# A change to a kernel

A Trainium2 kernel in raw Bass. Each change is traced through the code before it is run; then its result is given, and at the end why.

## The inputs

The reference program's inputs, by name, type and shape:

~~~text
x: float32 [1, 128, 256]
ctx_1024: float32 [1, 12544, 256]
mask_BxS2_ff1: float32 [1, 12544]
mask_BxSxS2_bk0: bool [1, 128, 12544]
L0_xattn_gamma_x: float32 [256]
L0_xattn_beta_x: float32 [256]
L0_xattn_gamma_l: float32 [256]
L0_xattn_beta_l: float32 [256]
L0_xattn_Wq: float32 [256, 512]
L0_xattn_Wkv: float32 [256, 1024]
L0_xattn_Wo: float32 [512, 256]
L0_attn_W_in: float32 [1024, 256]
L0_attn_conv_w: float32 [512, 1, 4]
L0_attn_conv_b: float32 [512]
L0_attn_A_log: float32 [512, 16]
L0_attn_D: float32 [512]
L0_attn_W_out: float32 [256, 512]
L0_ffn_shared_w1: float32 [256, 1024]
L0_ffn_shared_b1: float32 [1024]
L0_ffn_shared_w2: float32 [1024, 256]
L0_ffn_shared_b2: float32 [256]
L0_ffn_router_w: float32 [256, 8]
L0_ffn_router_b: float32 [8]
L0_ffn_exp_w1: float32 [8, 256, 1024]
L0_ffn_exp_b1: float32 [8, 1024]
L0_ffn_exp_w2: float32 [8, 1024, 256]
L0_ffn_exp_b2: float32 [8, 256]
L1_xattn_wq: float32 [256, 256]
L1_xattn_bq: float32 [256]
L1_xattn_wk: float32 [256, 256]
L1_xattn_bk: float32 [256]
L1_xattn_wv: float32 [256, 256]
L1_xattn_bv: float32 [256]
L1_attn_time_mix_k: float32 [1, 1, 256]
L1_attn_time_mix_v: float32 [1, 1, 256]
L1_attn_time_mix_r: float32 [1, 1, 256]
L1_attn_time_mix_g: float32 [1, 1, 256]
L1_attn_time_decay: float32 [16]
L1_attn_time_faaaa: float32 [16]
L1_attn_W_r: float32 [256, 256]
L1_attn_W_k: float32 [256, 256]
L1_attn_W_v: float32 [256, 256]
L1_attn_W_g: float32 [256, 256]
L1_attn_W_o: float32 [256, 256]
L1_attn_ln_w: float32 [256]
L1_attn_ln_b: float32 [256]
L1_ffn_W1: float32 [8, 256, 1024]
L1_ffn_b1: float32 [8, 1024]
L1_ffn_W2: float32 [8, 1024, 256]
L1_ffn_b2: float32 [8, 256]
L1_ffn_Wr: float32 [256, 8]
L1_ffn_br: float32 [8]
L2_xattn_ln_g: float32 [256]
L2_xattn_ln_b: float32 [256]
L2_xattn_w_in: float32 [1024, 256]
L2_xattn_wp_w1: float32 [128, 256]
L2_xattn_wp_b1: float32 [128]
L2_xattn_wp_ln_g: float32 [128]
L2_xattn_wp_ln_b: float32 [128]
L2_xattn_wp_w2: float32 [3, 128]
L2_xattn_wp_b2: float32 [3]
L2_xattn_w_out: float32 [256, 1024]
L2_xattn_b_out: float32 [256]
L2_attn_W_in: float32 [256, 1024]
L2_attn_W_conv: float32 [512, 1, 4]
L2_attn_b_conv: float32 [512]
L2_attn_W_xproj: float32 [512, 48]
L2_attn_W_dt: float32 [16, 512]
L2_attn_b_dt: float32 [512]
L2_attn_A_log: float32 [512, 16]
L2_attn_D: float32 [512]
L2_attn_W_out: float32 [512, 256]
L2_ffn_w1: float32 [256, 128]
L2_ffn_b1: float32 [128]
L2_ffn_w2: float32 [128, 8]
L2_ffn_b2: float32 [8]
L2_ffn_expert_W: float32 [8, 256, 256]
L2_ffn_expert_b: float32 [8, 256]
L3_attn_Wq: float32 [256, 256]
L3_attn_bq: float32 [256]
L3_attn_Wk: float32 [256, 256]
L3_attn_bk: float32 [256]
L3_attn_Wv: float32 [256, 256]
L3_attn_bv: float32 [256]
L3_ffn_W1: float32 [8, 256, 1024]
L3_ffn_b1: float32 [8, 1024]
L3_ffn_W2: float32 [8, 1024, 256]
L3_ffn_b2: float32 [8, 256]
~~~

## The kernel

This version passes the check below. Parts that the changes do not touch are left out, as marked.

~~~python
from contextlib import ExitStack
import numpy as np
import concourse.bass as bass
from concourse import mybir
P = 128
DIM = 256
DC = DIM // P
BANK = 512
EPS = 1e-5
ALU = mybir.AluOpType
ACT = mybir.ActivationFunctionType
AX = mybir.AxisListType
# ... lines 13 to 15 left out
MAX_CHUNK = 448
TILES = 7
# ... lines 18 to 29 left out
class Stage:
    def __init__(self, nc, name):
        self.nc, self.name = nc, name
        self.memory, self.sems, self.unstarted = ExitStack(), {}, []
# ... lines 34 to 36 left out
    def sb(self, name, shape, dt=F32):
        return self.memory.enter_context(self.nc.sbuf_tensor(f"{self.name}_{name}", shape, dt))
    def psum(self, name, banks=1):
        shape = [P, BANK] if banks == 1 else [P, banks, BANK]
        return self.memory.enter_context(self.nc.psum_tensor(f"{self.name}_{name}", shape, F32))
    def sem(self, name):
        if name not in self.sems:
            self.sems[name] = self.memory.enter_context(self.nc.semaphore(f"{self.name}_{name}"))
        return self.sems[name]
    def counted(self, name):
        if name not in self.sems:
            self.unstarted.append(self.sem(name))
        return self.sems[name]
# ... lines 50 to 59 left out
    S.unstarted = []
def after(eng, sem, n):
    eng.wait_ge(sem, n + 1)
class Link:
    def __init__(self, eng, sem):
        self.eng, self.sem, self.n = eng, sem, 0
# ... lines 66 to 69 left out
class Loads:
    def __init__(self, sem):
        self.sem, self.total = sem, 0
# ... lines 73 to 75 left out
def run_ahead(eng, steps, first, both, second, started=False):
# ... lines 77 to 83 left out
def norm_vector(dve, link, S, tag, x, xn, w, rows=P):
# ... lines 85 to 92 left out
def norm_scalar(act, S, tag, w, rows=P):
    act.wait_ge(S.sem(tag + "_var"), 1)
    act.activation(w[:rows, 9:10], w[:rows, 8:9], ACT.Sqrt).then_inc(S.sem(tag + "_std"), 1)
def turn_tensor(pe, S, tag, xn, ps, ident, ready=None):
    pe.wait_ge(S.sem(ready or tag + "_xn"), 1)
    for c in range(DC):
        last = pe.transpose(ps[:, c * P:(c + 1) * P], xn[:, c * P:(c + 1) * P], ident[:, :])
    last.then_inc(S.sem(tag + "_turned"), 1)
def turn_vector(dve, S, tag, xT, ps):
    dve.wait_ge(S.sem(tag + "_turned"), 1)
    dve.tensor_copy(xT[:, :, :], ps[:, 0:DIM].rearrange("p (c t) -> p c t", c=DC)).then_inc(
        S.sem(tag + "_xT"), 1)
    dve.wait_ge(S.sem(tag + "_xT"), 1)
def by_rows(w):
    return w.rearrange("(c p) n -> p c n", p=P)
def column(v):
    return v.rearrange("(c p) -> p c", p=P)
# ... lines 110 to 124 left out
    act.activation(probs, probs, ACT.Exp, accum_out=w[:, 1:2]).then_inc(S.sem(tag + "_exp"), 1)
class ExpertWeights:
    def __init__(self, nc, name, pairs, depth=4, small=()):
        self.S, self.pairs, self.depth = Stage(nc, name + "w"), pairs, depth
        self.small, self.loads = {}, Loads(self.S.sem("small"))
        for key, shape, parts in small:
            self.small[key] = (self.S.sb(key, shape), parts)
        self.w1 = [self.S.sb(f"w1_{k}", [P, DC, 1024]) for k in range(depth)]
        self.w2 = [self.S.sb(f"w2_{k}", [P, 8, DIM]) for k in range(depth)]
    def load(self, sp, e):
        S, k = self.S, e % self.depth
        first, second = self.pairs[e]
# ... lines 137 to 143 left out
        for buffer, parts in self.small.values():
# ... lines 145 to 158 left out
        S, k, last = self.S, e % self.depth, None
# ... lines 160 to 168 left out
        S, last = self.S, None
# ... lines 170 to 176 left out
        S, k, last = self.S, e % self.depth, None
# ... lines 178 to 185 left out
class AheadWeights:
    def __init__(self, nc, name, parts):
        self.S = Stage(nc, name)
        self.buffers = [(self.S.sb(key, shape), pieces) for key, shape, pieces in parts]
        self.loads = Loads(self.S.sem("loads"))
# ... lines 191 to 197 left out
        eng.wait_ge(self.S.sem("loads"), self.loads.total)
    def close(self):
        self.S.__exit__(None, None, None)
def l3_attn(nc, A, R):
    H, HD = 16, 16
    R.experts = ExpertWeights(nc, "l3f", [(A["L3_ffn_W1"][e], A["L3_ffn_W2"][e]) for e in range(8)], small=[
        ("b1r", [64, P], [(slice(0, 64), A["L3_ffn_b1"].rearrange("e (f p) -> (e f) p", p=P))]),
        ("b2", [8, DIM], [(slice(0, 8), A["L3_ffn_b2"])])])
    with Stage(nc, "l3a") as S:
        w, bias = R.ahead.tensors()
        xn, xT, nw = S.sb("xn", [P, DIM]), S.sb("xT", [P, DC, P]), S.sb("nw", [P, 16])
        qkv = S.sb("qkv", [P, 3 * DIM])
        qk, s, e, top = S.sb("qk", [P, DIM]), S.sb("s", [P, H]), S.sb("e", [P, H]), S.sb("top", [P, H])
        pt, pqk, pv = S.psum("pt"), S.psum("pqk"), S.psum("pv")
# ... lines 212 to 269 left out
        pt, pm = S.psum("pt"), S.psum("pm")
        ph = [S.psum(f"ph{b}", 2) for b in range(2)]
        py = [S.psum(f"py{b}") for b in range(2)]
# ... lines 273 to 340 left out
    X.S.__exit__(None, None, None)
    R.ahead.close()
# ... lines 343 to 359 stand in the diff
    def load(self, sp, m):
# ... lines 361 to 382 stand in the diff
        act.activation(self.gap[:, at], self.spread[:, at], ACT.Sqrt).then_inc(self.sem("root"), 1)
    def reciprocal(self, dve, k):
        at = self.pieces[k]
        dve.wait_ge(self.sem("root"), k + 1)
        dve.reciprocal(self.R.rs[:, at], self.gap[:, at]).then_inc(self.sem("columns"), 1)
    def turn(self, pe, k):
        at = self.pieces[k]
        pe.wait_ge(self.sem("columns"), k + 1)
        pe.transpose(self.bank[0:at.stop - at.start, k * P:(k + 1) * P], self.R.rs[:, at], self.R.ident[:, :]).then_inc(
# ... lines 392 to 396 left out
    def store(self, sp, k):
        at = self.pieces[k]
# ... lines 399 to 411 stand in the diff
    HEADS = 4
    with ExitStack() as mem:
        def sb(name, shape, dt=F32):
            return mem.enter_context(nc.sbuf_tensor(f"{S.name}_max_{name}", shape, dt))
        def ps(name, banks=1):
# ... lines 417 to 425 stand in the diff
        kb = [sb(f"kb{b}", [P, 4, MAX_CHUNK], BF16) for b in range(2)]
        near = [sb(f"near{p}", [P, HEADS, MAX_CHUNK], BF16) for p in range(2)]
        running = [sb(f"running{p}", [P, HEADS, MAX_CHUNK], BF16) for p in range(2)]
# ... lines 429 to 431 left out
        sem = lambda n: S.counted("max_" + n)
        number = lambda b, i: 2 * i + b
# ... lines 434 to 455 stand in the diff
                        after(sp, sem(f"differences{p}"), number(b, i) + 1)
                        after(sp, sem(f"sums{p}"), number(b, i) + 1)
                    sp.sem_inc(S.sem("max_begun"), 1)
                    sp.dma_start(kt_dram[n].squeeze(0), kf[b][:, :, :]).then_inc(sem(f"spilled{b}"), 16)
# ... lines 460 to 469 stand in the diff
                    for b in range(2):
                        load_next(b, i)
# ... lines 472 to 474 left out
                chunks.load(sp, 0, 0)
# ... lines 476 to 485 left out
            def _(dve):
                dve.wait_ge(S.sem("max_started"), 3)
                def scale(b, i):
                    after(dve, sem(f"raw{b}"), (i + 1) * 32)
                    dve.tensor_tensor(xin[b][:, :, :], raw[b][:, :, :],
                                      rs[b][:, :].unsqueeze(1).broadcast_to([P, DC, MAX_CHUNK]), ALU.mult).then_inc(
                        sem(f"scaled{b}"), 1)
                def rotate(b, i, p):
                    n = 2 * number(b, i) + p
                    if p == 0:
                        after(dve, sem(f"cs{b}"), (i + 1) * 32)
                    after(dve, sem(f"differences{p}"), number(b, i))
                    after(dve, sem(f"sums{p}"), number(b, i))
# ... lines 499 to 519 left out
                def both(ahead, now, to_come=None):
# ... lines 521 to 539 left out
                for p in range(2):
                    after(dve, sem(f"folded{p}"), 2 * steps + 1 + p)
                    dve.tensor_reduce(top[:, HEADS * p:HEADS * (p + 1)], running[p][:, :, :], AX.X, ALU.max).then_inc(
                        S.sem("top"), 1)
                dve.wait_ge(S.sem("top"), 2)
                dve.tensor_tensor(top[:, :], top[:, :], seed[:, :], ALU.max).then_inc(S.sem("top"), 1)
                dve.wait_ge(S.sem("top"), 3)
            @block.scalar
            def _(act):
                def other_keys(b, i, c):
                    if c == 0:
                        after(act, sem(f"k1_spilled{b}"), i * 16)
                    after(act, sem("k1_proj"), DC * number(b, i) + c + 1)
                    act.activation(k1[b][:, c, :], p1[:, 0:MAX_CHUNK], ACT.Identity,
                                   bias=bias1[:, c:c + 1]).then_inc(sem("k1_read"), 1)
                def round_keys(b, i, p):
                    after(act, sem(f"scored{b}"), 2 * i)
                    after(act, sem(f"differences{p}"), number(b, i) + 1)
# ... lines 558 to 570 left out
                def both(ahead, now):
# ... lines 572 to 583 left out
            def _(pe):
# ... lines 585 to 615 left out
                def both(ahead, now):
# ... lines 617 to 672 left out
class QueryRows:
    def __init__(self, nc, S, mem, rows, qT, copies):
        self.S, self.rows, self.qT, self.copies = S, rows, qT, copies
        self.scratch = nc.dram_tensor(f"{S.name}_q_parts", (3 * DC, P, P), BF16, kind="Internal").ap()
        self.rest = mem.enter_context(nc.sbuf_tensor(f"{S.name}_q_rest", [P, DC * P], F32))
        self.parts = mem.enter_context(nc.sbuf_tensor(f"{S.name}_q_parts_sb", [P, 3, DC * P], BF16))
    def gpsimd(self, pool):
        link = Link(pool, self.S.sem("q_link"))
# ... lines 681 to 700 left out
class KeyChunks:
    def __init__(self, nc, S, A, R, mem, heads, kc, kt_src, v_src, project, masks):
        def sb(name, shape, dt=F32):
            return mem.enter_context(nc.sbuf_tensor(f"{S.name}_att_{name}", shape, dt))
        self.S, self.masks, self.wide = S, masks, heads == 8
        if self.wide:
            self.kt_src = kt_src.rearrange("(a p) (j g d) (n k) -> n a g d (p j) k", a=2, g=2, d=32, k=CHUNK)
        else:
            self.kt_src = kt_src.rearrange("c p (n k) -> n c p k", k=CHUNK)
        self.v_src = v_src.rearrange("c p (n k) -> n p c k", k=CHUNK) if project else v_src.rearrange(
            "(n t p) d -> n p t d", t=TILES, p=P)
        self.kt = [sb(f"kt{b}", [P, kc, CHUNK]) if self.wide else sb(f"kt{b}", [STACK + 3, 16, CHUNK], BF16)
                   for b in range(2)]
        self.kt_count = 16 * 4 if self.wide else 16 * len(PARTS_OF_K)
        self.vin = [sb(f"vin{b}", [P, DC, CHUNK] if project else [P, TILES, DIM]) for b in range(2)]
        if masks == "query_key":
            self.mq = [sb(f"mq{b}", [P, CHUNK], U8) for b in range(2)]
            self.mask_src = A["mask_qk"].rearrange("q (n k) -> n q k", k=CHUNK)
    def load(self, sp, b, i):
        sem = lambda n: self.S.counted("att_" + n)
# ... lines 721 to 728 left out
def attend(nc, S, R, heads, per_chunk, q, chunks, w_v, bias_v, top, masks, O, sums, last_tile=None, side=None):
# ... lines 730 to 734 left out
    mem = ExitStack()
    project = w_v is not None
    kt, vin, kt_count = chunks.kt, chunks.vin, chunks.kt_count
    with mem:
        def sb(name, shape, dt=F32):
            return mem.enter_context(nc.sbuf_tensor(f"{S.name}_att_{name}", shape, dt))
# ... lines 741 to 744 left out
        pt = [sb(f"pt{b}", [P, 8, P]) for b in range(2)]
        zl, zr = sb("zl", [P, P]), sb("zr", [P, BANK])
        first_exp = sb("first_exp", [P, 1])
        if project:
            rs = sb("rs", [P, 2 * TILES])
# ... lines 750 to 759 left out
        sem = lambda n: S.counted("att_" + n)
# ... lines 761 to 776 left out
        with nc.Block() as block:
# ... lines 778 to 803 left out
            def _(dve):
# ... lines 805 to 821 left out
                def subtract(i, t):
# ... lines 823 to 860 left out
                        dve.tensor_copy(rs[:, :], R.rs[:, bass.ds(i * per_body, per_body)]).then_inc(sem("rs"), 1)
                        after(dve, sem("rs"), i + 1)
# ... lines 863 to 1019 left out
class SplitKeys:
    def __init__(self, nc, S, A, R, mem, src=None, halves=False, spare=None):
        def sb(name, shape, dt=F32):
            return mem.enter_context(nc.sbuf_tensor(f"{S.name}_side_{name}", shape, dt))
        self.S, self.per_chunk = S, 2 if halves else 1
        if spare is None:
            self.xin, self.rest = sb("xin", [P, DC, CHUNK]), sb("rest", [P, DC, CHUNK])
            self.kp = [sb(f"kp{b}", [P, 3, DC, CHUNK], BF16) for b in range(self.per_chunk)]
        else:
            self.xin, self.rest, part = spare.room_for_splitting()
            self.kp = [part]
        self.kf = self.xin
        self.src = (A["ctxT"].rearrange("(c p) k -> c p k", p=P) if src is None else src).rearrange(
            "c p (n k) -> n p c k", k=CHUNK)
        self.dst = R.KS.rearrange("c p (n k) -> n p c k", k=CHUNK)
    def sem(self, n):
        return self.S.counted("side_" + n)
# ... lines 1037 to 1046 left out
    def parts(self, b):
# ... lines 1048 to 1069 left out
    def low_half(self, dve, i, b, c):
        after(dve, self.sem("middle"), 2 * (2 * i + b) + c + 1)
        parts = self.parts(b)
        dve.tensor_tensor(parts[:, 2, c, :], self.rest[:, c, :], parts[:, 1, c, :], ALU.subtract).then_inc(
            self.sem("low"), 1)
    def subtract(self, pool, i, b):
        m = 2 * i + b
        parts = self.parts(b)
# ... lines 1078 to 1087 left out
class FirstChunk:
    def __init__(self, sb):
        stack = sb("first_kt", [P, 16 * CHUNK], BF16)
        self.kt = stack[0:STACK + 3].rearrange("p (h k) -> p h k", h=16)
        self.stack = stack
        self.high = sb("first_high", [P, DC, CHUNK], BF16)
        self.vin, self.mrow = sb("first_vin", [P, DC * CHUNK]), sb("first_mrow", [P, CHUNK])
# ... lines 1095 to 1099 left out
class Heads16:
    def __init__(self, nc, S, A, R, masks):
        self.nc, self.S, self.A, self.R, self.keyed = nc, S, A, R, masks == "key"
        first = R.first
        self.high, self.kt = [first.high], [first.kt]
        if self.keyed:
            self.vin = [first.vin[:, :].rearrange("p (c k) -> p c k", c=DC)]
            self.mrow = [first.mrow]
            self.mask_src = R.mask_bias.rearrange("o (n k) -> n o k", k=CHUNK)
        else:
            self.vin = [first.vin[:, :].rearrange("p (t d) -> p t d", t=TILES)]
            self.mask_src = A["mask_qk"].rearrange("q (n k) -> n q k", k=CHUNK)
        self.high_src = R.KS[0:DC].rearrange("c p (n k) -> n p c k", k=CHUNK)
        self.stack_src = R.KS.rearrange("c p (n k) -> n c p k", k=CHUNK)
        self.v_src = A["ctxT"].rearrange("(c p) (n k) -> n p c k", p=P, k=CHUNK) if self.keyed else A["ctx"].rearrange(
            "(n t p) d -> n p t d", t=TILES, p=P)
    def allocate(self, mem, q_rows, proj):
        nc, S = self.nc, self.S
        def sb(name, shape, dt=F32):
            return mem.enter_context(nc.sbuf_tensor(f"{S.name}_{name}", shape, dt))
# ... lines 1120 to 1131 left out
    def sem(self, n):
        return self.S.counted("fl_" + n)
    def load_high(self, sp, i, b):
        src, sem = self.high_src[bass.ds(i * 2 + b, 1)].squeeze(0), self.sem(f"high{b}")
# ... lines 1136 to 1160 left out
    def run(self, lead, q, qb, qb_turned, O, bias):
        nc, S, R, keyed, sem, q_rows = self.nc, self.S, self.R, self.keyed, self.sem, self.q_rows
# ... lines 1163 to 1167 left out
        mem = ExitStack()
# ... lines 1169 to 1198 left out
        first = 2 if keyed else 1
# ... lines 1200 to 1205 left out
        with mem:
            def sb(name, shape, dt=F32):
                return mem.enter_context(nc.sbuf_tensor(f"{S.name}_{name}", shape, dt))
            v = [sb(f"v{b}", [P, TILES, H, 17]) for b in range(2)]
            pt = [sb(f"prob{u}", [P, 4, P]) for u in range(4)]
            junk = [sb(f"junk{n}", [P, 2, SPLIT], BF16) for n in range(2)]
            top = [sb(f"top{b}", [P, H]) for b in range(2)]
            gap, fac, F = sb("gap", [P, H]), sb("fac", [P, H, 32]), sb("F", [P, BANK])
            topT, parts = sb("topT", [H, P]), sb("top_parts", [H, 3, P], BF16)
# ... lines 1215 to 1221 left out
            with nc.Block() as block:
# ... lines 1223 to 1277 left out
                                after(dve, sem("gap"), m - 1)
# ... lines 1279 to 1287 left out
                        def link(ins):
                            nonlocal k
                            k += 1
                            ins.then_inc(sem("split_link"), 1)
                            after(dve, sem("split_link"), m * 5 + k)
# ... lines 1293 to 1322 left out
                                    sem("gap"), 1)
# ... lines 1324 to 1345 left out
                def _(act):
# ... lines 1347 to 1349 left out
                    def quad(i, b, n, at):
# ... lines 1351 to 1355 left out
                        if keyed:
                            act.sem_inc(S.sem("exps_begun"), 1)
                            ins = act.activation(into, scores, ACT.Exp,
                                                 bias=R.mask_col[:, bass.ds(m * TILES + n // 4, 1)])
# ... lines 1360 to 1380 left out
                                after(act, sem("gap"), m + 1)
# ... lines 1382 to 1544 left out
def l3_xattn(nc, A, R):
    H = 16
    R.ahead = AheadWeights(nc, "l3aw", [
        ("w", [P, DC, 3 * DIM], [((slice(None), slice(None), slice(n * DIM, (n + 1) * DIM)), by_rows(A[f"L3_attn_{name}"]))
                                 for n, name in enumerate(("Wq", "Wk", "Wv"))]),
        ("bias", [P, 3 * DIM], [((slice(None), slice(n * DIM, (n + 1) * DIM)), A[f"L3_attn_{name}"].partition_broadcast(P))
                                for n, name in enumerate(("bq", "bk", "bv"))])])
    with R.heads_last.S as S:
        xn, nw = S.sb("xn", [P, DIM]), S.sb("nw", [P, 16])
        qb = [S.sb(f"qb{c}", [P, 8, P], BF16) for c in range(DC)]
        qb_turned = [S.sb(f"qb_turned{c}", [P, 8, P], BF16) for c in range(DC)]
        hm = S.sb("hm", [P, 8])
        R.ident16 = S.sb("ident16", [P, P], BF16)
# ... lines 1558 to 1602 left out
def turned_queries(act, S, qb, qb_turned):
    act.wait_ge(S.sem("masked_q"), 2)
    act.activation(qb_turned[1][0:64, :, :], qb[1][64:P, :, :], ACT.Copy).then_inc(S.sem("queries_last"), 1)
    act.activation(qb_turned[1][64:P, :, :], qb[1][0:64, :, :], ACT.Copy).then_inc(S.sem("queries_last"), 1)
# ... lines 1607 to 1614 left out
def l1_xattn(nc, A, R):
    H = 16
    R.folded = FoldedKeys(nc, A, R.first.vin)
    R.early = DecayWeights(nc, A)
    with R.heads.S as S:
        xn, xT, nw = S.sb("xn", [P, DIM]), S.sb("xT", [P, DC, P]), S.sb("nw", [P, 16])
        qb = [S.sb(f"qb{c}", [P, 8, P], BF16) for c in range(DC)]
# ... lines 1622 to 1632 left out
        pt, pq, _ = heads.ring
        loads = Loads(S.sem("loads"))
        class Lead:
            def __init__(self):
                self.late = Loads(S.sem("late_loads"))
# ... lines 1638 to 1657 left out
            def vector(self, dve):
# ... lines 1659 to 1661 left out
                dve.wait_ge(S.sem("loads"), loads.total)
# ... lines 1663 to 1667 left out
                masked_queries(dve, S, qT, qb, qb_turned, hm)
            def tensor(self, pe):
                turn_tensor(pe, S, "n", xn, pt, R.ident)
                pe.wait_ge(S.sem("n_xT"), 1)
                pe.wait_ge(S.sem("loads"), loads.total)
# ... lines 1673 to 1677 left out
        heads.run(Lead(), q, qb, qb_turned, O, bv)
def l0_xattn(nc, A, R):
    H, HD, KC = 8, 64, 4
    INNER = H * HD
    R.ahead = AheadWeights(nc, "l0aw", [("w_in", [P, DC, 1024], [(slice(None), by_rows(A["L0_attn_W_in"]))])])
    with Stage(nc, "l0x") as S:
        q = S.sb("q", [P, KC, P])
        qb = S.sb("qb", [P, KC, P], BF16)
        top = S.sb("top", [P, H])
        wk, wv = S.sb("wk", [P, DC, INNER]), S.sb("wv", [P, DC, INNER])
        bias_k, bias_v = S.sb("bias_k", [P, KC]), S.sb("bias_v", [P, INNER])
        kl, vl = S.sb("kl", [P, KC, P]), S.sb("vl", [P, H, HD])
# ... lines 1690 to 1695 stand in the diff
            xn, nw, nw2 = sb("xn", [P, DIM]), sb("nw", [P, 16]), sb("nw2", [P, 16])
            ln, lT = sb("ln", [P, DIM]), sb("lT", [P, DC, P])
            wq = sb("wq", [P, DC, INNER])
            gl, bl = sb("gl", [P, DIM]), sb("bl", [P, DIM])
            gx, bx = sb("gx", [P, DC]), sb("bx", [P, DC])
            bxb = sb("bxb", [P, DC, P])
            pt, pq, pk, pv = [mem.enter_context(nc.psum_tensor(f"l0x_p{n}", [P, BANK], F32)) for n in range(4)]
            pbk, pbv = pt, pq
# ... lines 1704 to 1710 stand in the diff
                @block.sync
                def _(sp):
                    keys.load(sp, 0)
# ... lines 1714 to 1716 left out
                    sp.dma_start(wk[:, :, :], by_rows(A["L0_xattn_Wk"])).then_inc(S.sem("wk"), 16)
                    keys.load(sp, 3)
                    sp.dma_start(wv[:, :, :], by_rows(A["L0_xattn_Wv"])).then_inc(S.sem("wv"), 16)
                    for m in range(keys.DEPTH, M):
                        keys.load(sp, m)
                        if m == 7:
                            sp.dma_start(mask[:, :], A["mask_row"]).then_inc(S.sem("masks"), 16)
                            sp.dma_start(R.mask_col[:, :], A["mask_turned"]).then_inc(S.sem("masks"), 16)
# ... lines 1725 to 1734 stand in the diff
                @block.scalar
                def _(act):
# ... lines 1737 to 1761 stand in the diff
                    norm_vector(dve, link, S, "n", R.x[:, :], xn[:, :], nw)
                    norm_vector(dve, link, S, "m", xn[:, :], ln[:, :], nw2)
# ... lines 1764 to 1778 stand in the diff
                            for c in range(DC):
                                dve.scalar_tensor_tensor(wk[:, c, :], wk[:, c, :], gx[:, c:c + 1], pmk[:, :], ALU.mult,
                                                         ALU.subtract)
                                dve.scalar_tensor_tensor(wv[:, c, :], wv[:, c, :], gx[:, c:c + 1], pmv[:, :], ALU.mult,
                                                         ALU.subtract)
                        if m == 8:
                            dve.wait_ge(S.sem("latent_scores"), 1)
                            for hh in range(4):
                                dve.tensor_reduce(ltop[:, hh:H:4],
                                                  lscores[hh][:, 0:2 * P].rearrange("q (p k) -> q p k", p=2), AX.X,
                                                  ALU.max)
                        if m + 1 == keys.EARLY:
                            keys.variance(dve, key_link, 0)
                        if m == keys.EARLY:
                            keys.reciprocal(dve, 0)
                        if m == keys.EARLY + 1:
                            keys.copy(dve, 0)
                    keys.variance(dve, key_link, 1)
# ... lines 1797 to 1799 left out
                def _(pe):
# ... lines 1801 to 1808 left out
                    pe.wait_ge(S.sem("wk"), 16)
# ... lines 1810 to 1817 left out
                    pe.wait_ge(S.sem("spread"), 2)
# ... lines 1819 to 1823 left out
                    for o in range(KC):
                        for c in range(DC):
                            pe.matmul(pbk[:, o:o + 1], wk[:, c, o * P:(o + 1) * P], bx[:, c:c + 1],
# ... lines 1827 to 1832 left out
                    for p in range(2):
                        for ab in range(2):
                            for hh in range(4):
                                rows = slice(32 * hh, 32 * hh + 32)
                                last = pe.matmul(lscores[hh][:, p * P:(p + 1) * P], qb[rows, 2 * ab + p, :],
# ... lines 1838 to 1846 left out
                        link(pool.tensor_scalar(terms[:, :], terms[:, :], -1.0, 1.0, ALU.mult, ALU.add))
                        link(pool.tensor_scalar(terms[:, :], terms[:, :], -10000.0, None, ALU.mult))
                    pool.sem_inc(S.sem("mask_made"), 1)
# ... lines 1850 to 1856 stand in the diff
        with ExitStack() as mem:
            def sb(name, shape, dt=F32):
                return mem.enter_context(nc.sbuf_tensor(f"l0x_{name}", shape, dt))
# ... lines 1860 to 1865 left out
            with nc.Block() as block:
# ... lines 1867 to 1871 left out
                def _(dve):
                    link = Link(dve, S.sem("finish_link"))
                    dve.memset(ones[:, :], 1.0).then_inc(S.sem("ones"), 1)
                    dve.wait_ge(S.sem("totals"), 1)
                    for n in range(2):
                        link(dve.reciprocal(rec[:, 4 * n:4 * n + 4, :], pr[n][:, :].rearrange("p (h q) -> p h q", h=4)))
                    for g in range(2):
                        rows = slice(64 * g, 64 * g + 64)
# ... lines 1880 to 1886 left out
                def _(pe):
# ... lines 1888 to 1891 left out
                    last.then_inc(S.sem("totals"), 1)
# ... lines 1893 to 1905 left out
def l2_xattn(nc, A, R):
# ... lines 1907 to 1912 left out
    w, bias = folded.w, folded.bias
    with Stage(nc, "l2x") as S:
# ... lines 1915 to 1919 left out
        cs, dec, gT = S.sb("cs", [P, H]), S.sb("dec", [P, H]), S.sb("gT", [P, 2, H])
# ... lines 1921 to 1928 left out
        rows = S.sb("rows", [H, DIM])
        small, late = Loads(S.sem("small_loads")), Loads(S.sem("late_loads"))
        with ExitStack() as mem:
            def sb(name, shape, dt=F32):
                return mem.enter_context(nc.sbuf_tensor(f"l2x_{name}", shape, dt))
# ... lines 1934 to 1954 left out
            rs = sb("rs", [P, 2 * TILES])
# ... lines 1956 to 2031 left out
                        dve.tensor_copy(rs[:, :], R.rs[:, bass.ds(i * 2 * TILES, 2 * TILES)]).then_inc(S.counted("rs"), 1)
# ... lines 2033 to 2098 left out
                        S.sem("M"), 1)
# ... lines 2100 to 2184 left out
                            pe.wait_ge(folded.S.sem("first"), 16)
# ... lines 2186 to 2270 left out
                    pe.wait_ge(S.sem("M"), 1)
# ... lines 2272 to 2313 left out
INNER, STATES, TAPS = 512, 16, 4
# ... lines 2315 to 2317 left out
        last = dve.tensor_scalar(xc[:, c, :], pad[:, c, 0:P], taps[:, c, 0:1], None, ALU.mult)
# ... lines 2319 to 2325 left out
        last = dve.tensor_scalar(xc[:, c, :], xc[:, c, :], bias[:, c:c + 1], None, ALU.add)
# ... lines 2327 to 2342 left out
def mamba(nc, A, R, name, weights, selective, experts=None):
# ... lines 2344 to 2364 left out
        pt, pi, pg, po = S.psum("pt"), S.psum("pi"), S.psum("pg"), S.psum("po")
        pd, py = S.psum("pd"), S.psum("py")
        loads = Loads(S.sem("loads"))
# ... lines 2368 to 2396 left out
                dve.wait_ge(S.sem("loads"), loads.total)
# ... lines 2398 to 2464 left out
                act.wait_ge(S.sem("loads"), loads.total)
# ... lines 2466 to 2488 left out
                pe.wait_ge(S.sem("loads"), loads.total)
# ... lines 2490 to 2511 left out
    R.experts = ExpertWeights(nc, "l0f", [(A["L0_ffn_shared_w1"], A["L0_ffn_shared_w2"])] + [
        (A["L0_ffn_exp_w1"][e], A["L0_ffn_exp_w2"][e]) for e in range(8)], small=[
        ("b1r", [72, P], [(slice(0, 64), A["L0_ffn_exp_b1"].rearrange("e (f p) -> (e f) p", p=P)),
                          (slice(64, 72), A["L0_ffn_shared_b1"].rearrange("(f p) -> f p", p=P))]),
        ("b2", [8, DIM], [(slice(0, 8), A["L0_ffn_exp_b2"])]),
        ("b2s", [P, DIM], [(slice(0, P), A["L0_ffn_shared_b2"].partition_broadcast(P))]),
# ... lines 2518 to 2522 left out
    R.ahead = AheadWeights(nc, "l2aw", [("w_in", [P, DC, 1024], [(slice(None), by_rows(A["L2_attn_W_in"]))])])
# ... lines 2524 to 2527 left out
class DecayWeights:
    def __init__(self, nc, A):
        self.S, self.A, self.H = Stage(nc, "l1a"), A, 16
        S = self.S
        self.w = S.sb("w", [P, 5, DC, DIM])
        self.mixc, self.omm = S.sb("mixc", [P, 4, DC]), S.sb("omm", [P, 4, DC])
        self.td, self.u = S.sb("td", [P, self.H]), S.sb("u", [P, self.H])
        self.lnw, self.lnb = S.sb("lnw", [P, DIM]), S.sb("lnb", [P, DIM])
        self.lag, self.later, self.hm = S.sb("lag", [P, P]), S.sb("later", [P, P]), S.sb("hm", [P, 8])
        self.wm, self.att = S.sb("wm", [P, self.H, P]), S.sb("att", [P, self.H, P])
        self.decay_loads, self.loads = Loads(S.sem("decay_loads")), Loads(S.sem("loads"))
    def load_decays(self, sp):
        A, loads = self.A, self.decay_loads
# ... lines 2541 to 2545 left out
        A, loads = self.A, self.loads
# ... lines 2547 to 2555 left out
        S = self.S
# ... lines 2557 to 2563 left out
        S = self.S
# ... lines 2565 to 2567 left out
        S, H = self.S, self.H
        link = Link(pool, S.sem("decay_link"))
# ... lines 2570 to 2576 left out
        pool.wait_ge(S.sem("loads"), self.loads.total)
# ... lines 2578 to 2806 left out
    def __init__(self, nc, A, room):
        self.S, self.A = Stage(nc, "l2w"), A
        self.mean, self.gb = room[:, 0:self.W], room[:, self.W:self.W + DIM].rearrange("p (c t) -> p c t", c=DC)
        S = self.S
        self.w = S.sb("w", [P, DC, self.W])
        self.g, self.b = S.sb("g", [P, DC]), S.sb("b", [P, DC])
        self.bias, self.bb = S.sb("bias", [P, self.W]), S.sb("bb", [P, DC, P])
        self.first = S.sb("first", [P, DC, CHUNK])
        self.loads = Loads(S.sem("loads"))
# ... lines 2816 to 3075 left out
        def sb(name, shape, dt=F32):
            return memory.enter_context(nc.sbuf_tensor(name, shape, dt))
# ... lines 3078 to 3136 left out
~~~

## The check

Each version is built for the chip and then run in the instruction-level simulator with its race detector on. The run must end, and the outputs must be finite and agree with the reference within bounds. A version can fail by a data race, a semaphore race, a deadlock, NaN or inf, wrong values, a read of memory that it has not written, or a refusal by the build. The simulator fills memory that was never written with NaN and refuses most reads of bytes that still belong to an earlier tile. The race detector takes semaphore waits and drains, with what follows from them, as order. Queue order serves between TensorE's matmuls and transposes, except in the row-tile case below; on another engine it does not order a compute instruction's write after an earlier compute instruction's read, whatever the distance. It also counts as data races, when nothing orders them, two engines on one PSUM bank and 32-partition quadrant, reads included; two matmuls from different row tiles of one tiling mode into one bank and quadrant; and two Pool instructions in which different Q7 cores both read or both write the same 16 partitions, the cores being counted from each operand's start partition. A wait on an engine's compute instruction covers its earlier compute instructions. Most reads of SBUF or PSUM bytes last written under another tensor's name are refused, padding included.

## Change 1, to the kernel above

~~~diff
--- before.py
+++ after.py
@@ -343,17 +343,22 @@
 class KeyStats:
     DEPTH = 4
     EARLY = 10
-    def __init__(self, nc, S, A, R, mem):
+    BY_SCALAR = 2
+    SCALAR_FROM = 5
+    def __init__(self, nc, S, A, R, mem, rows):
         def sb(name, shape, dt=F32):
             return mem.enter_context(nc.sbuf_tensor(f"{S.name}_stats_{name}", shape, dt))
+        self.total, self.minus = [sb(n, [P, R.keys // P]) for n in ("total", "minus")]
+        self.junk = [sb(f"junk{t}", [P, DIM]) for t in range(self.BY_SCALAR)]
         self.S, self.R, self.M = S, R, R.keys // CHUNK
         self.src = A["ctx"].rearrange("(n t p) d -> n p t d", t=TILES, p=P)
         n, early = R.keys // P, self.EARLY * TILES
         self.pieces = [slice(0, early), slice(early, n)]
+        self.parts = [((0, self.SCALAR_FROM), (self.SCALAR_FROM, self.EARLY)), ((self.EARLY, self.M),)]
         self.raw = [sb(f"raw{b}", [P, TILES, DIM]) for b in range(self.DEPTH)]
         self.st = sb("st", [P, n, 6])
         self.spread, self.gap = sb("spread", [P, n]), sb("gap", [P, n])
-        self.rows = [sb(f"rows{k}", [P, P]) for k in range(2)]
+        self.rows = rows
         self.bank = mem.enter_context(nc.psum_tensor(f"{S.name}_stats_bank", [P, BANK], F32))
     def sem(self, n):
         return self.S.sem("stats_" + n)
@@ -361,22 +366,51 @@
         b = m % self.DEPTH
         if m >= self.DEPTH:
             sp.wait_ge(self.sem("read"), m - self.DEPTH + 1)
+            if self.by_scalar(m - self.DEPTH):
+                sp.wait_ge(self.sem("squared"), m - self.DEPTH - self.SCALAR_FROM + 1)
         sp.dma_start(self.raw[b][:, :, :], self.src[m]).then_inc(self.sem(f"raw{b}"), 16)
     def stats(self, dve, m):
         b = m % self.DEPTH
         dve.wait_ge(self.sem(f"raw{b}"), 16 * (m // self.DEPTH + 1))
-        for t in range(TILES):
+        for t in range(self.by_scalar(m), TILES):
             last = dve.bn_stats(self.st[:, m * TILES + t, :], self.raw[b][:, t, :])
         last.then_inc(self.sem("read"), 1)
+    def by_scalar(self, m):
+        return self.BY_SCALAR if m >= self.SCALAR_FROM else 0
+    def squares_about_mean(self, act, m):
+        b, first = m % self.DEPTH, m * TILES
+        both = slice(first, first + self.BY_SCALAR)
+        act.wait_ge(self.sem(f"raw{b}"), 16 * (m // self.DEPTH + 1))
+        if m > self.SCALAR_FROM:
+            act.wait_ge(self.sem("squared"), m - self.SCALAR_FROM)
+        for t in range(self.BY_SCALAR):
+            last = act.activation(self.junk[t][:, :], self.raw[b][:, t, :], ACT.Identity,
+                                  accum_out=self.total[:, first + t:first + t + 1])
+        last.then_inc(self.sem("totals"), 1)
+        act.wait_ge(self.sem("totals"), m - self.SCALAR_FROM + 1)
+        act.activation(self.minus[:, both], self.total[:, both], ACT.Copy, scale=-1.0 / DIM).then_inc(self.sem("minus"), 1)
+        act.wait_ge(self.sem("minus"), m - self.SCALAR_FROM + 1)
+        for t in range(self.BY_SCALAR):
+            last = act.activation(self.junk[t][:, :], self.raw[b][:, t, :], ACT.Square,
+                                  bias=self.minus[:, first + t:first + t + 1],
+                                  accum_out=self.spread[:, first + t:first + t + 1])
+        last.then_inc(self.sem("squared"), 1)
     def variance(self, dve, link, k):
         at = self.pieces[k]
-        st, spread, gap = self.st[:, at, :], self.spread[:, at], self.gap[:, at]
-        dve.wait_ge(self.sem("read"), at.stop // TILES)
-        link(dve.tensor_tensor(gap, st[:, :, 1], st[:, :, 4], ALU.subtract))
-        link(dve.tensor_tensor(spread, st[:, :, 2], st[:, :, 5], ALU.add))
-        link(dve.tensor_tensor(gap, gap, gap, ALU.mult))
-        link(dve.scalar_tensor_tensor(spread, gap, DIM / 4, spread, ALU.mult, ALU.add))
-        dve.tensor_scalar(spread, spread, 1.0 / DIM, EPS, ALU.mult, ALU.add).then_inc(self.sem("variance"), 1)
+        last = at.stop // TILES
+        dve.wait_ge(self.sem("read"), last)
+        for first, stop in self.parts[k]:
+            view = lambda ap: ap[:, first * TILES:stop * TILES].rearrange(
+                "p (m t) -> p m t", t=TILES)[:, :, self.by_scalar(first):]
+            column = lambda n: view(self.st[:, :, n])
+            spread, gap = view(self.spread), view(self.gap)
+            link(dve.tensor_tensor(gap, column(1), column(4), ALU.subtract))
+            link(dve.tensor_tensor(spread, column(2), column(5), ALU.add))
+            link(dve.tensor_tensor(gap, gap, gap, ALU.mult))
+            link(dve.scalar_tensor_tensor(spread, gap, DIM / 4, spread, ALU.mult, ALU.add))
+        dve.wait_ge(self.sem("squared"), last - self.SCALAR_FROM)
+        dve.tensor_scalar(self.spread[:, at], self.spread[:, at], 1.0 / DIM, EPS, ALU.mult, ALU.add).then_inc(
+            self.sem("variance"), 1)
     def root(self, act, k):
         at = self.pieces[k]
         act.wait_ge(self.sem("variance"), k + 1)
@@ -399,13 +433,31 @@
         sp.wait_ge(self.sem("copied"), k + 1)
         sp.dma_start(self.R.rs_row.rearrange("o (t p) -> (o t) p", p=P)[at], self.rows[k][0:at.stop - at.start, :]).then_inc(
             self.sem(f"stored{k}"), 16)
-def rotated_keys(nc, S, A, R, qb, w_k, bias_k, other, top, chunks, seed):
+class KeyPassLoads:
+    def __init__(self, nc, S, A, R):
+        self.S = S
+        self.raw_src = A["ctxT"].rearrange("(c p) (n k) -> n p c k", p=P, k=MAX_CHUNK)
+        self.rs_src = R.rs_row.rearrange("o (n k) -> (o n) k", k=MAX_CHUNK)
+        self.turn_src = [A[n].rearrange("p (n k) -> n p k", k=MAX_CHUNK) for n in ("c_cos", "c_sin")]
+        self.raw = [S.sb(f"max_raw{b}", [P, DC, MAX_CHUNK]) for b in range(2)]
+        self.rows = [S.sb(f"stats_rows{k}", [P, P]) for k in range(2)]
+        self.rs = [S.sb(f"max_rs{b}", [P, MAX_CHUNK]) for b in range(2)]
+        self.cs = [S.sb(f"max_cs{b}", [P, 2, MAX_CHUNK]) for b in range(2)]
+    def sem(self, n):
+        return self.S.counted("max_" + n)
+    def keys(self, sp, b, i):
+        sp.dma_start(self.raw[b][:, :, :], self.raw_src[bass.ds(2 * i + b, 1)].squeeze(0)).then_inc(self.sem(f"raw{b}"), 16)
+    def factors(self, sp, b, i):
+        sp.dma_start(self.rs[b][:, :], self.rs_src[bass.ds(2 * i + b, 1)].broadcast_to([P, MAX_CHUNK])).then_inc(
+            self.sem(f"raw{b}"), 16)
+    def turns(self, sp, b, i):
+        for n in range(2):
+            sp.dma_start(self.cs[b][:, n, :], self.turn_src[n][bass.ds(2 * i + b, 1)].squeeze(0)).then_inc(
+                self.sem(f"cs{b}"), 16)
+def rotated_keys(nc, S, A, R, qb, w_k, bias_k, other, top, chunks, seed, loads):
     nc = S.nc
     steps = R.keys // MAX_CHUNK // 2
-    rs_src = R.rs_row.rearrange("o (n k) -> (o n) k", k=MAX_CHUNK)
-    raw_src = A["ctxT"].rearrange("(c p) (n k) -> n p c k", p=P, k=MAX_CHUNK)
-    cos = A["c_cos"].rearrange("p (n k) -> n p k", k=MAX_CHUNK)
-    sin = A["c_sin"].rearrange("p (n k) -> n p k", k=MAX_CHUNK)
+    raw, rs, cs = loads.raw, loads.rs, loads.cs
     kt_dram = R.KT.rearrange("c p (n k) -> n p c k", k=MAX_CHUNK)
     k1_dram = R.K1.rearrange("c p (n k) -> n p c k", k=MAX_CHUNK)
     w1, bias1 = other
@@ -417,9 +469,6 @@
             shape = [P, BANK] if banks == 1 else [P, banks, BANK]
             return mem.enter_context(nc.psum_tensor(f"{S.name}_max_{name}", shape, F32))
         xin = [sb(f"xin{b}", [P, DC, MAX_CHUNK]) for b in range(2)]
-        raw = [sb(f"raw{b}", [P, DC, MAX_CHUNK]) for b in range(2)]
-        rs = [sb(f"rs{b}", [P, MAX_CHUNK]) for b in range(2)]
-        cs = [sb(f"cs{b}", [P, 2, MAX_CHUNK]) for b in range(2)]
         terms = [sb(f"terms{p}", [P, 4, MAX_CHUNK]) for p in range(2)]
         kf = [sb(f"kf{b}", [P, 4, MAX_CHUNK]) for b in range(2)]
         k1 = [sb(f"k1{b}", [P, DC, MAX_CHUNK]) for b in range(2)]
@@ -434,22 +483,15 @@
         with nc.Block() as block:
             @block.sync
             def _(sp):
-                def load_keys(b, i):
-                    n = bass.ds(number(b, i), 1)
-                    sp.dma_start(raw[b][:, :, :], raw_src[n].squeeze(0)).then_inc(sem(f"raw{b}"), 16)
-                    sp.dma_start(rs[b][:, :], rs_src[n].broadcast_to([P, MAX_CHUNK])).then_inc(sem(f"raw{b}"), 16)
-                def load_turns(b, i):
-                    n = bass.ds(number(b, i), 1)
-                    sp.dma_start(cs[b][:, 0, :], cos[n].squeeze(0)).then_inc(sem(f"cs{b}"), 16)
-                    sp.dma_start(cs[b][:, 1, :], sin[n].squeeze(0)).then_inc(sem(f"cs{b}"), 16)
                 def load_next(b, i):
                     after(sp, sem("k1_proj"), DC * number(b, i) + DC)
                     sp.sem_inc(S.sem("max_begun"), 1)
-                    load_keys(b, i + 1)
+                    loads.keys(sp, b, i + 1)
+                    loads.factors(sp, b, i + 1)
                     after(sp, sem("a_read"), 2 * number(b, i) + 2)
                     after(sp, sem("b_read"), 2 * number(b, i) + 2)
                     sp.sem_inc(S.sem("max_begun"), 1)
-                    load_turns(b, i + 1)
+                    loads.turns(sp, b, i + 1)
                 def spill(b, i):
                     n = bass.ds(number(b, i), 1)
                     for p in range(2):
@@ -460,10 +502,6 @@
                     after(sp, sem("k1_read"), DC * (number(b, i) + 1))
                     sp.sem_inc(S.sem("max_begun"), 1)
                     sp.dma_start(k1_dram[n].squeeze(0), k1[b][:, :, :]).then_inc(sem(f"k1_spilled{b}"), 16)
-                sp.wait_ge(S.sem("stats_stored0"), 16)
-                for b in range(2):
-                    load_keys(b, 0)
-                    load_turns(b, 0)
                 sp.wait_ge(S.sem("stats_stored1"), 16)
                 ahead = 2
                 with sp.Fori(0, steps - 1 - ahead) as i:
@@ -1690,6 +1728,7 @@
         klb = S.sb("klb", [P, KC, P], BF16)
         ltop = S.sb("ltop", [P, H])
         w1k, b1k = S.sb("w1k", [P, DC, DIM]), S.sb("b1k", [P, DC])
+        pass_loads = KeyPassLoads(nc, S, A, R)
         with ExitStack() as mem:
             def sb(name, shape, dt=F32):
                 return mem.enter_context(nc.sbuf_tensor(f"l0x_{name}", shape, dt))
@@ -1704,7 +1743,7 @@
             pmk, pmv = [mem.enter_context(nc.psum_tensor(f"l0x_pm{n}", [P, BANK], F32)) for n in range(2)]
             gxb = sb("gxb", [P, DC, P])
             lscores = (pt, pq, pk, pv)
-            keys = KeyStats(nc, S, A, R, mem)
+            keys = KeyStats(nc, S, A, R, mem, pass_loads.rows)
             M = keys.M
             mask = sb("mask", [R.keys // P, P])
             with nc.Block() as block:
@@ -1725,10 +1764,16 @@
                     sp.dma_start(w1k[:, :, :], by_rows(A["L1_xattn_wk"])).then_inc(S.sem("w1k"), 16)
                     sp.dma_start(b1k[:, :], column(A["L1_xattn_bk"]), allow_slow_non_contiguous=True).then_inc(
                         S.sem("w1k"), 16)
+                    for b in range(2):
+                        pass_loads.keys(sp, b, 0)
+                        pass_loads.turns(sp, b, 0)
                     keys.store(sp, 0)
                     sp.wait_ge(S.sem("mask_made"), 1)
                     sp.dma_start(R.mask_bias.rearrange("o (t p) -> (o t) p", p=P), mask[:, :]).then_inc(
                         S.sem("mask_out"), 16)
+                    sp.wait_ge(S.sem("stats_stored0"), 16)
+                    for b in range(2):
+                        pass_loads.factors(sp, b, 0)
                     sp.wait_ge(S.sem("mask_out"), 16)
                     sp.wait_ge(S.sem("w1k"), 32)
                     keys.store(sp, 1)
@@ -1737,25 +1782,30 @@
                     vectors = S.sem("vectors")
                     act.dma_start(gl[:, :], A["L0_xattn_gamma_l"].partition_broadcast(P)).then_inc(vectors, 16)
                     act.dma_start(bl[:, :], A["L0_xattn_beta_l"].partition_broadcast(P)).then_inc(vectors, 16)
+                    act.dma_start(gx[:, :], column(A["L0_xattn_gamma_x"]), allow_slow_non_contiguous=True).then_inc(
+                        S.sem("columns"), 16)
+                    act.dma_start(bx[:, :], column(A["L0_xattn_beta_x"]), allow_slow_non_contiguous=True).then_inc(
+                        S.sem("columns"), 16)
                     norm_scalar(act, S, "n", nw)
-                    act.dma_start(gx[:, :], column(A["L0_xattn_gamma_x"]), allow_slow_non_contiguous=True).then_inc(
-                        vectors, 16)
                     norm_scalar(act, S, "m", nw2)
-                    act.dma_start(bx[:, :], column(A["L0_xattn_beta_x"]), allow_slow_non_contiguous=True).then_inc(
-                        vectors, 16)
                     act.wait_ge(S.sem("q_proj"), 1)
                     act.activation(qb[:, :, :], pq[:, :].rearrange("p (c t) -> p c t", c=KC), ACT.Copy, scale=HD ** -0.5)
                     heads_apart_scalar(act, q, pq, HD ** -0.5).then_inc(S.sem("q"), 1)
+                    keys.squares_about_mean(act, keys.SCALAR_FROM)
                     act.wait_ge(S.sem("latents_proj"), 1)
                     act.activation(klb[:, :, :], pk[:, :].rearrange("p (c t) -> p c t", c=KC), ACT.Copy)
                     heads_apart_scalar(act, kl, pk, 1.0)
                     act.activation(vl[:, :, :], pv[:, :].rearrange("p (h d) -> p h d", h=H), ACT.Copy).then_inc(
                         S.sem("latents"), 1)
+                    keys.squares_about_mean(act, keys.SCALAR_FROM + 1)
                     act.wait_ge(S.sem("bias_proj"), 1)
                     act.activation(bias_k[:, :], pbk[:, 0:KC], ACT.Copy)
                     act.activation(bias_v[:, :], pbv[:, :], ACT.Copy).then_inc(S.sem("banks_read"), 1)
-                    for k in range(2):
-                        keys.root(act, k)
+                    for m in range(keys.SCALAR_FROM + 2, M):
+                        keys.squares_about_mean(act, m)
+                        if m == keys.EARLY:
+                            keys.root(act, 0)
+                    keys.root(act, 1)
                 @block.vector
                 def _(dve):
                     link, key_link = Link(dve, S.sem("dve_link")), Link(dve, S.sem("stats_link"))
@@ -1764,15 +1814,16 @@
                     for m in range(M):
                         keys.stats(dve, m)
                         if m == 0:
-                            dve.wait_ge(S.sem("vectors"), 64)
+                            dve.wait_ge(S.sem("vectors"), 32)
                             link(dve.tensor_tensor(ln[:, :], ln[:, :], gl[:, :], ALU.mult))
                             dve.tensor_tensor(ln[:, :], ln[:, :], bl[:, :], ALU.add).then_inc(S.sem("ln"), 1)
+                        if m == 1:
+                            turn_vector(dve, S, "l", lT, pt)
+                            dve.wait_ge(S.sem("columns"), 32)
                             dve.tensor_copy(bxb[:, :, :], bx[:, :].unsqueeze(2).broadcast_to([P, DC, P])).then_inc(
                                 S.sem("spread"), 1)
                             dve.tensor_scalar(gxb[:, :, :], gx[:, :].unsqueeze(2).broadcast_to([P, DC, P]), 1.0 / DIM, None,
                                               ALU.mult).then_inc(S.sem("spread"), 1)
-                        if m == 1:
-                            turn_vector(dve, S, "l", lT, pt)
                         if m == 6:
                             dve.wait_ge(S.sem("bias_proj"), 1)
                             dve.wait_ge(S.sem("means_proj"), 1)
@@ -1850,7 +1901,7 @@
         sums = S.sb("sums", [P, H, P])
         with ExitStack() as mem:
             chunks = KeyChunks(nc, S, A, R, mem, H, KC, R.KT, A["ctxT"].rearrange("(c p) k -> c p k", p=P), True, None)
-            rotated_keys(nc, S, A, R, qb, wk, bias_k, (w1k, b1k), top, chunks, ltop)
+            rotated_keys(nc, S, A, R, qb, wk, bias_k, (w1k, b1k), top, chunks, ltop, pass_loads)
             O = S.psum("O")
             side = SplitKeys(nc, S, A, R, mem, R.K1, halves=True)
             attend(nc, S, R, H, 2, q, chunks, wv, bias_v, top, None, O, sums, last_tile=(kl, vl), side=side)
~~~

### Trace

1. Hunks in order.
- `KeyStats`: `BY_SCALAR`, `SCALAR_FROM`, tensors `total`, `minus`, `junk`, table `parts`; `rows` comes from outside.
- `load` gains a wait on `squared`; `stats` skips tiles 0 and 1 from m=5; `squares_about_mean` is new; `variance` works on views.
- `KeyPassLoads` holds `raw`, `rows`, `rs`, `cs` in `S`, on counted semaphores `max_raw{b}`, `max_cs{b}`.
- `rotated_keys` loses its buffers, its first loads and the `stats_stored0` wait.
- The first `l0_xattn` block: first pass loads on sync, `gx`/`bx` moved to semaphore `columns`, squares interleaved on scalar, `spread` work moved from m=0 to m=1.

2. Does a raw buffer get overwritten while ScalarE still reads it? Buffer is m%4. `load(9)` refills buffer 1, read at m=5: `read` >= 6 and `squared` >= 9-4-5+1 = 1, which is the increment of m=5. `load(10)` waits `squared` >= 2, and `load(M-1)` waits M-9, the count after m=M-5. `load(8)` refills m=4, where `by_scalar` is 0 and only VectorE reads. Each refill has both readers behind it. The same waits stop a later DMA from meeting an earlier wait on `raw{b}`.

3. ScalarE hazards in `squares_about_mean`. At m=5, Identity writes `junk[0]`, `junk[1]` and total columns 35, 36; the second increments `totals` to 1. The wait for 1 covers both. Copy writes `minus[35:37]`, increments `minus` to 1, then a wait for 1. Square rewrites the junks after the totals wait, and increments `squared` to 1. At m=6 the wait `squared` >= 1 precedes the next Identity, so the junk rewrites are ordered. A middle trip, m=10, waits `squared` >= 5 and `totals` >= 6; the last waits M-6 and M-5. All operands are SBUF fp32 with [P,1] bias and accumulator columns, forms that this engine takes.

4. Arithmetic. The scale -1/256 gives minus the mean, and the accumulated Square gives the sum about the mean. The VectorE path still forms M2 sums plus 64·gap², also a sum over 256 elements. The common `tensor_scalar` divides both by 256 and adds EPS. The two paths agree.

5. Are unwritten columns of `st` or `gap` read? Parts for k=0 are (0,5) with offset 0 and (5,10) with offset 2; k=1 has (10,M) with offset 2. `view` takes columns first*7 to stop*7, splits by 7 and keeps `[self.by_scalar(first):]`, exactly the tiles that `stats` writes. `spread` tiles 0 and 1 come from Square. The `gap` columns of scalar tiles are first written by `root`, before `reciprocal` reads them. The lambdas are used within their own trip, and the local `column` shadows the global only inside `variance`.

6. Are the two engines' writes to `spread` ordered where they meet? The VectorE writes have inner range 2..6, ScalarE writes tiles 0..1; the bytes are disjoint. The full-width `tensor_scalar` comes after `squared` >= 5 for k=0 (m=5..9) and >= M-5 for k=1. `root` follows `variance`. Each VectorE read after write goes through `link`. Closed.

7. Deadlock, scalar side. Scalar runs q, squares(5), latents, squares(6), bias banks, squares(7) through squares(10), root(0), the rest, root(1). squares(5) needs `load(5)`, behind `read` >= 2; VectorE reaches this at m=1 before the `l_turned` wait. squares(6) needs `read` >= 3, available at m=2. VectorE stops at m=6 on `bias_proj` and `means_proj`; the printed PE lines place `spread` before that work, and it comes at m=1. At m=8 VectorE waits `latent_scores`, which needs scalar's `latents` and `banks_read`; these lie beyond squares(6), whose load needs only read 3. No cycle there.

8. Deadlock around piece 0. VectorE at m=9 waits `squared` >= 5 after its own stats(9). squares(9) needs `load(9)`, with read >= 6 and squared >= 1, both earlier. squares(10) stands before `root(0)`: its load needs read >= 7 and squared >= 2. VectorE at m=10 waits for root 1, and nothing in squares(10) depends on stats(10). At the end, `variance(1)` waits for M-5 squares, and root(1) comes after them. This chain drains.

9. Does the later `spread` block PE before it turns `ln`? VectorE at m=1 waits `l_turned`, then writes lT, then increments `spread`. PE waits for `spread` at line 1818, after the `wk` wait and the work in between. The turn itself lies in omitted lines 1801 to 1808; q and latent projections consume lT, so a turn placed ahead of them is consistent. `bx` reaches its PE matmul through `columns` 32 and `spread` 2; `gx` reaches VectorE likewise. `vectors` now receives 32 and the printed wait asks for 32. Any other wait on it would be in omitted lines.

10. Name clashes: `stats_columns` and `stats_totals` carry the prefix, so they differ from `columns` and `totals`.

11. Pass loads. `keys` adds 16 and `factors` 16 to `max_raw{b}`; `turns` adds 32 to `max_cs{b}`. With the start increment, each first wait is for 33, the full sum, so both DMAs must have completed, as the Trainium skill's DMA page requires of a full count. The start code is left out; by `counted`, the names enter `unstarted` at first use in the first block and stay for the start. An increment there commutes with the DMA ones. The next trip's loads follow `k1_proj` or `a_read`/`b_read`, so no earlier wait can take their counts.

12. Does `factors` read DRAM before it is written? Chunks 0 and 1 span 896 keys, rows 0 to 6. `store(0)` writes rows 0 to 69, and sync waits `stats_stored0` >= 16 first. `store(1)` touches rows from 70. Later chunks follow `stats_stored1`, and sync keeps the stored0 wait behind it. The `rows` buffers now outlive the first block, so the second store's source is not reused by the pass.

13. Names and lifetime: the four buffer families sit in `S` before `mem` opens and keep one name from DMA to consumer. No printed line writes them otherwise.

14. Space. Raw 7168, rows 1024, rs 3584, cs 7168: 18944 bytes per partition now live into `attend`. The pass's peak grows by only the 1024 bytes of rows. Printed `attend` tensors include side buffers of 35840, pt 8192, and chunks of 43008, less than the pass's roughly 64 KB of own buffers beside the same chunks. The resident total cannot be formed because R's tensors are omitted; a refusal is possible but not indicated.

15. Forecast. No fault is established. The riskiest new access is ScalarE's read of `raw[b]` against the refill, closed by `sp.wait_ge(self.sem("squared"), m - self.DEPTH - self.SCALAR_FROM + 1)`. Residual doubt lies in space during `attend` and in the omitted start code. A pass is expected.

Verdict before the run: it passes the check (chance of passing: 80 in 100).

### Result

The version passed the check. It also gave the right result on a Trainium2 chip.

## Why change 1 passed

A near version failed with a data race:

~~~text
RaceCondition: Single-core race (core 0)
WRITE(l0x_stats_junk0) without proper synchronization with prior op WRITE(l0x_stats_junk0) which is Activation instruction #31, but this WRITE is only synchronized with Activation instructions through #30.
Prior Instruction I-173 : ACT Activation wait:S[l0x_stats_minus]>=1 out=[dt.float32@l0x_stats_junk0_set:[[256, 128], [1, 256]], dt.float32@l0x_stats_spread_set+35:[[98, 128], [1, 1]]] in=[dt.float32@l0x_stats_raw1_set:[[1792, 128], [1, 256]], dt.float32@l0x_stats_minus_set+35:[[98, 128], [1, 1]], 1, 0] func=ActivationFunctionType.Square 
[cut]
~~~

From that version to this one (the hunks that bear on the fault; 7 others are left out):

~~~diff
--- before.py
+++ after.py
@@ -382,4 +382,6 @@
         both = slice(first, first + self.BY_SCALAR)
         act.wait_ge(self.sem(f"raw{b}"), 16 * (m // self.DEPTH + 1))
+        if m > self.SCALAR_FROM:
+            act.wait_ge(self.sem("squared"), m - self.SCALAR_FROM)
         for t in range(self.BY_SCALAR):
             last = act.activation(self.junk[t][:, :], self.raw[b][:, t, :], ACT.Identity,
~~~

The easiest place to break was the reuse of `junk[0]` and `junk[1]` from one `squares_about_mean` call to the next. ScalarE writes both twice per call. Inside a call, the waits on `totals` and `minus` order the Squares after the Identities. Between calls, `act.wait_ge(self.sem("squared"), m - self.SCALAR_FROM)` orders the next Identities after the last Squares. At m=6 it waits for 1, which the second Square of m=5 gives, and a wait on an engine's compute instruction covers its earlier compute instructions.

The near version lacks that line. Its message names the prior write: the Square at `spread_set+35`, reading `raw1`, which is m=5, tile 0. The writes count as ordered only through Activation #30, one short of #31. That fits the `minus` wait, which covers nothing after the Copy. The later write is not printed; likely it is the Identity of m=6. Its remaining wait, on `raw2`, gives nothing, because `load(6)` refills the buffer of m=2, for which `by_scalar` is 0, and so never waits on `squared`.

The deciding rule is the check's: off TensorE, queue order between compute instructions does not stand in for a wait. The message confirms it for two ScalarE writes. Nothing reads `junk`, so chip harm from that overlap is doubtful; the near version is not run there. This version also ran correctly on the chip.

The trace in hindsight. Step 3 decided it, with the `squared` wait before the next Identity. Step 15 called the `raw[b]` refill the riskiest access; the near run failed on the junks instead.

One step is false. Step 7 says of `latents` and `banks_read` that "these lie beyond squares(6)". The `latents` increment stands before `squares_about_mean(act, keys.SCALAR_FROM + 1)`; only `banks_read` comes after it. No cycle follows.

Step 14 left out the first block: 17920 bytes of pass buffers, 2048 of junk and 784 of `total` and `minus` join it, 20752 in all. The pass settles space there and in `attend`.

Steps 7, 9 and 11 rested on left-out PE or start lines; the pass settles those doubts for the simulator.

To carry over. When work with scratch outputs moves onto ScalarE and repeats, check that each repeat waits for the previous call's last write to that scratch, even if nothing reads it; a wait tied to the input buffer may come too late.
